# A change to a kernel

A Trainium2 kernel in raw Bass. Each change is traced through the code before it is run; then its result is given, and at the end why.

## The inputs

From the reference program:

~~~python
kernel_name = 'mk_vit_tower_d2_tok_img256_r4_281842'
~~~

The reference program's inputs, by name, type and shape:

~~~text
x: float32 [16, 64, 128, 64]
L0_tok_W: float32 [64, 1152]
L0_attn_qkv_w: float32 [192, 64]
L0_attn_qkv_b: float32 [192]
L0_attn_proj_w: float32 [64, 64]
L0_attn_proj_b: float32 [64]
L0_attn_bias_table: float32 [104]
L0_ffn_route_id: int32 [64]
L0_ffn_Wi: float32 [128, 64]
L0_ffn_bi: float32 [128]
L0_ffn_Wr: float32 [2, 16, 128, 128]
L0_ffn_br: float32 [2, 16, 128]
L0_ffn_Ws: float32 [2, 1, 128, 128]
L0_ffn_bs: float32 [2, 1, 128]
L0_ffn_Wo: float32 [64, 128]
L0_ffn_bo: float32 [64]
L1_attn_qkv_w: float32 [192, 64]
L1_attn_proj_w: float32 [64, 64]
L1_attn_proj_b: float32 [64]
L1_ffn_Wg: float32 [64, 8]
L1_ffn_bg: float32 [8]
L1_ffn_W1: float32 [8, 64, 128]
L1_ffn_b1: float32 [8, 128]
L1_ffn_W2: float32 [8, 128, 64]
L1_ffn_b2: float32 [8, 64]
~~~

## The kernel

This version passes the check below. Parts that the changes do not touch are left out, as marked.

~~~python
from contextlib import ExitStack
import concourse.bass as bass
from concourse import mybir
F32 = mybir.dt.float32
BF16 = mybir.dt.bfloat16
I32 = mybir.dt.int32
ALU = mybir.AluOpType
ACT = mybir.ActivationFunctionType
AX = mybir.AxisListType
B, C, T, V_LEN = 16, 64, 128, 64
N_TOK = 1024
P = 128
JT = N_TOK // P
H, HD = 8, 8
HID = 128
E = 8
G = 4
EPS = 1e-5
PARTS = 3
PROD = PARTS * PARTS * HD
WINDOW = 7
K_MAX = 96
K_NAT = 96
K_ALL = K_MAX + PARTS
UNITS = 16
HEAD_GROUPS = [(0, 1, 2, 3, 4, 5, 6, 7)]
ROWS_H = 0
HEADS = 4
SUPER = 32
SUPERS = 4
N_ACC = SUPERS // 2
LEAD = 14
TURN = 5
RING_USES = SUPER + 1
TILES = 8
ATTN = SUPERS * SUPER
DMA_QK = (PARTS + 1) * PARTS * 16
DMA_MAX = HEADS * 16
N_TILES = 2 * B * ATTN
FAR = 2.0 ** 100
SIDE_BANKS = {
    "TOKA": ((1,), (0,)), "TOKB": ((0,),), "TOKC": ((0,),), "TR": ((0,),), "QK": ((0, 1),), "QV": ((0, 1),),
    "CT": ((0,), (1,)), "OTR": ((0,),), "PROJ": ((0, 1),), "H1": ((0, 1),), "L0": ((0,), (1,)),
    "L1": ((0,), (1,)), "WO": ((0,),), "GATE": ((0, 1),), "MT": ((0,),), "OUT": ((0,),), "FY0": ((1,),),
}
class Lin:
    def __init__(self, k, c):
        self.k, self.c = k, c
    def __add__(self, n):
        return Lin(self.k + n.k, self.c + n.c) if isinstance(n, Lin) else Lin(self.k, self.c + n)
    __radd__ = __add__
    def __sub__(self, n):
        return self + (-n)
    def __mul__(self, n):
        return Lin(self.k * n, self.c * n)
    __rmul__ = __mul__
def side_parts(stages):
    for name, b, *more in stages:
        n = {"RL": 4 * PARTS, "SCR": 1 + PARTS}.get(name, max(len(SIDE_BANKS.get(name, ())), 1))
        for k in range(n):
            yield (name, b, k, k == n - 1, *more)
def buffer_of(a, b):
    if isinstance(b, int):
        if (a, b) == (0, 0):
            return 1
        if (a, b) == (1, B - 1):
            return 0
    return a
def loads_before(a, b):
    if isinstance(b, int):
        if (a, b) == (0, 0):
            return 0
        if (a, b) == (1, B - 1):
            return b
    return b - 1 if a == 0 else b + 1
def tiles_before_free(a, b):
    if a == 0:
        return 0 if isinstance(b, int) and b == 0 else (2 * b - 2) * ATTN
    return 2 * b * ATTN if isinstance(b, int) and b == B - 1 else (2 * b + 1) * ATTN
def side_schedule(r, f1, f2, f3, first=False, last=False):
    at = {n: [] for n in range(2 * ATTN)}
    def put(n, name, b, *more, every=2):
        for k, part in enumerate(side_parts([(name, b, *more)])):
            at[n + every * k].append(part)
    def middle_of(b, n):
        for dn, name, *more in ((0, "CT"), (5, "OTR"), (8, "PROJ", 0), (11, "LN1", "a"),
                                (17, "LN2", "a"), (18, "BO"), (25, "TR", "a"), (28, "H1"), (32, "L0"),
                                (38, "L1"), (44, "WO"), (47, "LN1", "1"), (53, "LN2", "1"),
                                (61, "TR", "1"), (64, "QK", 1), (68, "QV", 1)):
            put(n + dn, name, b, *more)
    def short_middle_of(b, n):
        for dn, name, *more in ((0, "CT"), (4, "OTR"), (6, "PROJ", 0), (8, "LN1", "a"),
                                (12, "LN2", "a"), (12, "BO"), (18, "TR", "a"), (20, "H1"), (22, "L0"),
                                (26, "L1"), (30, "WO"), (32, "LN1", "1"), (36, "LN2", "1"),
                                (42, "TR", "1"), (44, "QK", 1), (46, "QV", 1), (54, "SCR", 1),
                                (54, "VC", 1), (58, "RL", 1)):
            put(n + dn, name, b, *more, every=0 if name in ("SCR", "RL") else 2)
    if first:
        put(0, "ZK", 1)
        short_middle_of(r, 4)
        put(72, "HO0", r + 1)
    else:
        put(2, "SCR", r, 1)
        put(3, "VC", r, 1)
        put(16, "RL", r, 1)
    if f2:
        put(4, "LX", r + 2, 0)
    if f1:
        put(4, "CT", r - 1)
        put(10, "OTR", r - 1)
        put(13, "PROJ", r - 1, 1)
        put(16, "LN1", r - 1, "m")
        put(22, "LN2", r - 1, "m")
        put(30, "TR", r - 1, "m")
        put(33, "GATE", r - 1)
        put(40, "RANK", r - 1)
        put(44, "MT", r - 1)
        put(48, "FW", r - 1)
        for k in range(E + 1):
            put(51 + 3 * k, f"FY{k}", r - 1)
        put(82, "OUT", r - 1)
    if f2:
        put(78, "TOKA", r + 2)
        put(83, "LX", r + 2, 1)
        put(97, "TOKB", r + 2)
        put(102, "TOKC", r + 2)
        put(105, "LN1", r + 2, "0")
        put(111, "LN2", r + 2, "0")
        put(119, "TR", r + 2, "0")
        put(122, "QK", r + 2, 0)
        put(126, "QV", r + 2, 0)
        put(131, "VC", r + 2, 0)
        put(135, "SCR", r + 2, 0)
        put(144, "RL", r + 2, 0)
        put(232, "HO0", r + 2)
    if f3:
        put(96, "WCL", r + 1)
        put(120, "WCA", r + 1)
        if last:
            put(130, "ZK", 0)
            short_middle_of(r + 1, 135)
        else:
            middle_of(r + 1, 133)
    put(150, "HO1", r)
    for parts in at.values():
        banks = [bk for x in parts if x[0] in SIDE_BANKS for bk in SIDE_BANKS[x[0]][x[2]]]
        assert len(banks) == len(set(banks)), parts
    return at
def program_phases():
    start = [("TOKA", 0), ("LX", 0, 1), ("TOKB", 0), ("TOKC", 0), ("LN1", 0, "0"),
             ("LN2", 0, "0"), ("TR", 0, "0"), ("QK", 0, 0), ("QV", 0, 0), ("SCR", 0, 0),
             ("VC", 0, 0), ("RL", 0, 0), ("HO0", 0)]
    first = {n: [] for n in range(ATTN)}
    for n, *stages in ((0, ("LX", 1, 0)), (8, ("TOKA", 1), ("LX", 1, 1)), (16, ("TOKB", 1)),
                       (20, ("TOKC", 1)), (24, ("LN1", 1, "0")), (30, ("LN2", 1, "0")),
                       (38, ("TR", 1, "0")), (44, ("QK", 1, 0), ("WCL", 0)), (50, ("QV", 1, 0)),
                       (54, ("SCR", 1, 0), ("VC", 1, 0)), (62, ("RL", 1, 0)), (80, ("WCA", 0))):
        for k, part in enumerate(side_parts(stages)):
            first[n + 2 * k].append(part)
    ending = side_schedule(B - 1, True, False, False)
    last = {n: [] for n in range(ATTN)}
    end = []
    for n in sorted(ending):
        for x in ending[n]:
            if x[0] in ("SCR", "VC", "RL"):
                continue
            if n < ATTN:
                last[n].append(x)
            else:
                end.append(x)
    f1 = side_schedule(B, True, False, False)
    end += [x for n in sorted(f1) for x in f1[n] if x[0] not in ("SCR", "VC", "RL", "HO1")]
    return [
        ("serial", None, 0, list(side_parts(start))),
        ("first", None, 0, first),
# ... lines 176 to 182 left out
LOOP_FROM, LOOP_TO = 2, B - 2
def side_counts(side, before):
    found, now = {}, dict(before)
    steps = side if isinstance(side, dict) else {0: side}
    for s in sorted(steps):
        for n, (name, _, k, is_last, *_) in enumerate(steps[s]):
            found[s, n] = dict(now)
            if is_last:
                now[name] = now.get(name, 0) + 1
            if name in SIDE_BANKS:
                for bk in SIDE_BANKS[name][k]:
                    now[f"bank{bk}"] = now.get(f"bank{bk}", 0) + 1
    return found, now
NAMES = ["LX", "TOKA", "TOKB", "TOKC", "LN1", "LN2", "TR", "QK", "QV", "SCR", "VC", "RL", "HO0", "HO1",
         "CT", "OTR", "ZK", "PROJ", "BO", "H1", "L0", "L1", "WO", "GATE", "RANK", "MT", "OUT", "WCL", "WCA",
         "bank0", "bank1", "FW"] + [f"FY{k}" for k in range(E + 1)]
def counted_phases():
# ... lines 200 to 224 left out
def before_phase(kind, it):
    if kind == "first":
        return None
    if kind == "last":
        return 1, B - 2
    return (0, 0) if isinstance(it, int) and it == 0 else (1, it - 1)
def tower_kernel(nc, x, w_dft, dft, const, onehot, qk_w, v_w, pw, qk_scale, wi, routed, shared, wo, bo,
                 table, route, wg, w1, b2, w2, out):
    with ExitStack() as ctx:
        def sb(name, shape, dt=F32):
            return ctx.enter_context(nc.sbuf_tensor(name, shape, dt))
        def bank(name):
            return ctx.enter_context(nc.psum_tensor(name, [P, 512], F32))
        def sem(name):
            return ctx.enter_context(nc.semaphore(name))
        QA = [sb(f"q_rows{a}", [K_ALL, H, N_TOK], BF16) for a in (0, 1)]
        KA = [sb(f"k_rows{a}", [K_ALL, H, N_TOK], BF16) for a in (0, 1)]
        VZ = [sb(f"v_padded{a}", [P, JT, H, 32]) for a in (0, 1)]
# ... lines 243 to 245 left out
        mres = sb("max_residue", [P, 2, HEADS, 4])
        mpart = sb("max_parts", [P, 2, HEADS, PARTS, 4], BF16)
        mrow = sb("max_rows", [PARTS * 4 * HEADS, 2, P], BF16)
        acc_sb = sb("acc_sb", [P, N_TOK])
        xt = sb("x_rows", [P, 8, 256])
        xe = sb("x_edge", [P, V_LEN])
# ... lines 252 to 254 left out
        XT = sb("ln_rows", [P, 512])
        Vn = sb("v_natural", [P, JT, 64])
        rec = sb("reciprocals", [P, 2, 4, H])
        OT = sb("attn_or_mask_rows", [P, 512])
        MTf = OT
        WC = sb("group_weights", [P, G, 2, HID + 1])
        WS = sb("shared_weights", [P, 2, HID + 1])
        HE = sb("hidden", [P, E, N_TOK])
        AB, QF = HE[:, 4, :], HE[:, 5, :]
        PT = HE[:, 6:8, :].rearrange("p e n -> p (e n)").bitcast(BF16)[:, 0:PARTS * N_TOK]\
            .rearrange("p (i n) -> p i n", i=PARTS)
        yacc = sb("y_sum", [P, 512])
        gs = sb("gate_scores", [P, JT, E])
# ... lines 268 to 271 left out
        CT = sb("const", [P, P + 200])
# ... lines 273 to 279 left out
        WQK = [sb(f"w_qk{a}", [P, P]) for a in (0, 1)]
        WV = [sb(f"w_v{a}", [P, 64]) for a in (0, 1)]
        WP = [sb(f"w_proj{a}", [P, 64]) for a in (0, 1)]
        scl = sb("qk_scale", [P, 1])
        bqk = [sb(f"b_qk{a}", [P, 1]) for a in (0, 1)]
        bv = [sb(f"b_v{a}", [P, 64]) for a in (0, 1)]
        bp = [sb(f"b_proj{a}", [P, 64]) for a in (0, 1)]
        bi = sb("b_in", [P, 1])
        bg = sb("b_gate", [P, E])
        b1 = sb("b_1", [P, E])
        MS = sb("mask_far", [P, E, HID], BF16)
        WI = sb("w_in", [P, HID])
        WO = sb("w_out", [P, 64])
        bob = sb("b_out", [P, 64])
        WG = sb("w_gate", [P, E])
        W1 = sb("w_1", [P, E, HID])
        W2 = sb("w_2", [P, E, 64])
        B2 = sb("b_2", [P, 64])
        dftc = sb("dft", [18, 16])
        T3 = sb("bias_table", [WINDOW, WINDOW])
        routes = sb("routes", [1, B * G], I32)
        scr = [nc.dram_tensor(f"q_scratch{a}", (PARTS, 64, N_TOK), BF16, kind="Internal").ap()
               for a in (0, 1)]
        scr_k = [nc.dram_tensor(f"k_scratch{a}", (H, PARTS, HD, N_TOK), BF16, kind="Internal").ap()
                 for a in (0, 1)]
        NAT = [bank("nat0"), bank("nat1"), bank("nat2")]
        ST = [bank("st0"), bank("st1")]
        ACC = bank("acc")
        SIDE = [bank("side0"), bank("side1")]
        s_dft = sem("dft_in")
        s_dma, s_dve, s_pool, s_pe, s_act = (sem(n) for n in
                                             ("set_dma", "set_dve", "set_pool", "set_pe", "set_act"))
        nat_ready, nat_free, negm_ready = sem("nat_ready"), sem("nat_free"), sem("negm_ready")
        mchain, parts_ready, keys_clear = sem("mchain"), sem("parts_ready"), sem("keys_clear")
        maxrow_in = [sem("maxrow_in0"), sem("maxrow_in1")]
        st_ready, exp_done, pv_done = sem("st_ready"), sem("exp_done"), sem("pv_done")
        acc_free = sem("acc_free")
        side_full = [sem("side_full0"), sem("side_full1")]
        side_free = [sem("side_free0"), sem("side_free1")]
        x_in, x_used, edge_in, ab_ready = sem("x_in"), sem("x_used"), sem("edge_in"), sem("ab_ready")
        h0n_ready, h1n_ready, ho0, ho1 = sem("h0n_ready"), sem("h1n_ready"), sem("ho0"), sem("ho1")
        ln_d, ln_p, xt_ready, xt_used = sem("ln_d"), sem("ln_p"), sem("xt_ready"), sem("xt_used")
        qk_act, split_p, vn_ready, vc_done = sem("qk_act"), sem("split_p"), sem("vn_ready"), sem("vc_done")
        scr_out = sem("scr_out")
        qk_in = [sem("qk_in0"), sem("qk_in1")]
        tail_d, hres, rec_ready = sem("tail_d"), sem("hres"), sem("rec_ready")
        bo_done, hid_ready, wc_in, wc_ready = sem("bo_done"), sem("hid_ready"), sem("wc_in"), sem("wc_ready")
# ... lines 327 to 331 left out
        PHASES = counted_phases()
        block = ctx.enter_context(nc.Block())
        def counter(reg):
            def at(n):
                if isinstance(n, Lin):
                    if n.k:
                        assert n.k * LOOP_FROM + n.c > 0 and n.k > 0, (n.k, n.c)
                        return reg[0] * n.k + n.c
                    n = n.c
                return max(n, 0)
            return at
        def run_phases(eng, reg, body):
            for kind, it, n0, side, found in PHASES:
                if kind == "loop":
                    with eng.Fori(LOOP_FROM, LOOP_TO) as r:
                        reg[0] = r
                        body("pair", it, n0, side, found)
                else:
                    body(kind, it, n0, side, found)
        def over(n, d):
            return Lin(n.k // d, n.c // d) if isinstance(n, Lin) else n // d
        def n_tiles(kind):
            return 2 * ATTN if kind == "pair" else ATTN
        def vc_index(a, b):
            if a == 1:
                return 2 * b + 3 if isinstance(b, Lin) or b < B - 1 else 2 * b + 2
            return 2 * b if isinstance(b, Lin) or b > 0 else 1
        HALVES = (slice(0, 64), slice(64, P))
        ON = sq
        N_SET_DMA = [0]
        SET_DVE, SET_POOL, SET_PE, SET_ACT = 14, 8, 2, 0
        @block.sync
        def _(eng):
            reg = [None]
            at = counter(reg)
            def alone(_):
                eng.sem_inc(sp_passed, 1)
            n_dma = [0]
            def load(dst, src, done=s_dma):
                eng.dma_start(dst, src).then_inc(done, 16)
                n_dma[0] += 16 if done is s_dma else 0
            def load_x(b, half):
                item = x[b if isinstance(b, int) else reg[0] * b.k + b.c]
                for hh in range(2):
                    eng.dma_start(xt[64 * hh:64 * hh + 64, :, :],
                                  item.rearrange("c (m h j) v -> c m h (j v)", h=2, j=4)
                                  [:, 8 * half:8 * half + 8, hh]).then_inc(x_in, 16)
                if half == 0:
                    for hh in range(2):
                        eng.dma_start(xe[64 * hh:64 * hh + 64, :], item[:, T - 1, :]).then_inc(edge_in, 16)
# ... lines 382 to 388 left out
            for c7 in range(WINDOW):
                load(T3[c7:c7 + 1, :], table[WINDOW - 1 - c7:2 * WINDOW - 1 - c7].unsqueeze(0))
            load(scl[:, :], qk_scale)
            twice = (slice(0, 64), slice(64, P))
            for half in twice:
                load(WI[half, :], wi[0:64])
                load(WG[half, :], wg[0:64])
                load(W1[half, :, :], w1[0:64])
                for a in (0, 1):
                    load(WQK[a][half, :], qk_w[a, 0:64])
                    load(WV[a][half, :], v_w[a, 0:64])
                    for c in range(HEADS):
                        for g in range(2):
                            row, head = half.start + HD * (2 * c + g), HD * (HEADS * g + c)
                            load(WP[a][row:row + HD, :], pw[a, head:head + HD])
            load(WO[:, :], wo)
            load(bob[:, :], bo.unsqueeze(0).to_broadcast([P, 64]))
            load(WS[:, :, :], shared)
            load(W2[:, :, :], w2)
            load(bi[:, :], wi[64].unsqueeze(1))
            load(bg[:, :], wg[64:65].to_broadcast([P, E]))
            for e in range(E):
                load(b1[:, e:e + 1], w1[64, e].unsqueeze(1))
            for a in (0, 1):
                load(bqk[a][:, :], qk_w[a, 64].unsqueeze(1))
                load(bv[a][:, :], v_w[a, 64:65].to_broadcast([P, 64]))
                load(bp[a][:, :], pw[a, 64:65].to_broadcast([P, 64]))
            load(routes[:, :], route.unsqueeze(0))
            N_SET_DMA[0] = n_dma[0]
            eng.wait_ge(s_dve, SET_DVE)
# ... lines 419 to 422 left out
            for a in (1, 0):
                for s in range(PARTS):
                    row = PROD + WINDOW * s
                    load(QA[a][row:row + WINDOW, :, :],
                         hot[0:WINDOW, :].unsqueeze(1).to_broadcast([WINDOW, H, N_TOK]))
                    load(KA[a][row:row + WINDOW, :, :],
                         PT[0:WINDOW, s, :].unsqueeze(1).to_broadcast([WINDOW, H, N_TOK]))
            N_SET_DMA.append(n_dma[0])
            eng.wait_ge(s_dma, n_dma[0])
            def max_dma(kind, it, n0, q, last=False):
                a, b, g, half = super_of(kind, it, q)
                v0 = over(n0, SUPER)
                turn = RING_USES * (v0 + q + 1) + (0 if last else TURN)
                alone(eng.wait_ge(nat_free, at(turn + 1)))
                for hh in range(HEADS):
                    eng.dma_start(QA[buffer_of(a, b)][K_MAX:K_ALL, HEADS * g + hh, half * 512:half * 512 + 512],
                                  mrow[4 * PARTS * hh:4 * PARTS * hh + 4 * PARTS, q % 2, :])\
                        .then_inc(maxrow_in[q % 2], 16)
            def side_stage(stage, n, tile=0):
                name, b, k, _, *more = stage
                if name in ("RL", "SCR") and tile:
                    alone(eng.wait_ge(st_ready, tile))
                if name == "LX":
                    half = more[0]
                    alone(eng.wait_ge(x_used, at(2 * b + half)))
                    load_x(b, half)
                elif name == "SCR":
                    u = buffer_of(more[0], b)
                    if k == 0:
                        alone(eng.wait_ge(split_p, at(4 * (n["SCR"] + 1))))
                        alone(eng.wait_ge(qk_in[u], at(DMA_QK * loads_before(more[0], b))))
                        eng.dma_start(scr[u].rearrange("i p n -> p i n"), PT[0:64, :, :]).then_inc(scr_out, 16)
                    else:
                        eng.dma_start(scr_k[u][:, k - 1], PT[64:P, k - 1, :]).then_inc(scr_out, 16)
                elif name == "RL":
                    a = more[0]
                    u = buffer_of(a, b)
                    if k == 0:
                        alone(eng.wait_ge(scr_out, at(16 * (1 + PARTS) * (n["RL"] + 1))))
                        alone(eng.wait_ge(st_ready, at(tiles_before_free(a, b))))
                        if a == 1 and b in (0, B - 1):
                            alone(eng.wait_ge(keys_clear, 1 if b == 0 else 2))
                    i, j = k // (PARTS + 1), k % (PARTS + 1)
                    if j < PARTS:
                        row = PARTS * HD * i + HD * j
                        eng.dma_start(QA[u][row:row + HD, :, :],
                                      scr[u][i, 0:64, :].rearrange("(h d) n -> d h n", d=HD))\
                            .then_inc(qk_in[u], 16)
                    else:
                        eng.dma_start(KA[u][PARTS * HD * i:PARTS * HD * (i + 1), :, :],
                                      scr_k[u].rearrange("h j d n -> (j d) h n")).then_inc(qk_in[u], 16)
                elif name == "WCL":
                    alone(eng.wait_ge(hid_ready, at(6 * b)))
                    for g in range(G):
                        idx = b * G + g if isinstance(b, int) else reg[0] * (b.k * G) + (b.c * G + g)
                        e = eng.value_load(routes[0:1, bass.ds(idx, 1)], min_val=0, max_val=15)
                        eng.dma_start(WC[:, g, :, :], routed[bass.ds(e, 1)].squeeze(0)).then_inc(wc_in, 16)
                elif name == "OUT":
                    item = b if isinstance(b, int) else reg[0] * b.k + b.c
                    alone(eng.wait_ge(out_ready, at(b + 1)))
                    eng.dma_start(out[item].rearrange("(p j) d -> p j d", j=JT), ot[:, :, :])\
                        .then_inc(out_dma, 16)
            def body(kind, it, n0, side, found):
                if kind == "serial":
                    for k, stage in enumerate(side):
                        side_stage(stage, found[0, k])
                    return
                if kind == "first":
                    max_dma(kind, it, n0, 0)
# ... lines 492 to 502 left out
        def _(eng):
# ... lines 504 to 520 left out
            def side_bank(n, k, use=0, passed=None):
                eng.wait_ge(side_free[k], at(n[f"bank{k}"] + use))
                if passed is not None:
                    eng.sem_inc(passed, 1)
                return SIDE[k]
            def natural(n, rows, w, cols):
                both = side_bank(n, 0), side_bank(n, 1)
                for j in range(4):
                    for par, half in enumerate(HALVES):
                        mm = eng.matmul(both[par][:, j * cols:j * cols + cols], rows[half, j * P:j * P + P],
                                        w[half, :], start=(j == 0), stop=True, skip_group_check=True)
                        if j == 3:
                            mm.then_inc(side_full[par], 1)
            def tok_block(n, dst, cols, rhs):
                for j in range(4):
                    mm = eng.matmul(dst[:, 0:cols], Wf[:, j, :, :].rearrange("p a o -> p (a o)"), rhs(j),
                                    start=(j == 0), stop=(j == 3))
                return mm
            def side_stage(stage, n, tile, slot):
# ... lines 540 to 560 left out
                elif name == "TR":
# ... lines 562 to 567 left out
                    mm.then_inc(side_full[0], 1)
                elif name == "QK":
                    eng.wait_ge(xt_ready, at(n["TR"]))
                    both = side_bank(n, 0), side_bank(n, 1)
# ... lines 572 to 664 left out
            def turn(n0, q, last=False):
                place = 0 if last else TURN
                v = over(n0, SUPER) + q
                eng.wait_ge(parts_ready, at(v))
                eng.wait_ge(nat_free, at(RING_USES * v + place - len(NAT) + 1))
                eng.matmul(NAT[place % len(NAT)][0:PARTS * 4 * HEADS, 0:P],
                           mpart[:, (q - 1) % 2, :, :, :].rearrange("p h i q -> p (h i q)"),
                           ident_b[:, :], start=True, stop=True).then_inc(nat_ready, 1)
            def nat(kind, it, n0, m):
                q, j = m // SUPER, m % SUPER
                a, b, g, half = super_of(kind, it, q)
                u = buffer_of(a, b)
                if q % SUPERS == 0 and j == 0:
                    eng.wait_ge(qk_in[u], at(DMA_QK * (loads_before(a, b) + 1)))
                place = j + (j >= TURN)
                eng.wait_ge(nat_free, at(RING_USES * (over(n0, SUPER) + q) + place - len(NAT) + 1))
                h, c, kh = HEADS * g + j // 8, half * 512 + j % 8 // 2 * P, j % 2
                eng.matmul(NAT[place % len(NAT)][:, :], QA[u][0:K_NAT, h, c:c + P],
                           KA[u][0:K_NAT, h, kh * 512:kh * 512 + 512], start=True, stop=True)\
                    .then_inc(nat_ready, 1)
            def hidden_out(side, found, n, back):
                for name, b, *_ in side.get(n, ()):
                    if name == "FW":
                        eng.wait_ge(he_ready, at(2 * E * (b + 1) - back))
            def scores(kind, it, n0, n, side, found):
# ... lines 690 to 697 left out
                t, h = i // HEADS, HEADS * g + i % HEADS
                eng.matmul(ST[n % 2][:, :], KA[u][0:K_ALL, h, t * P:t * P + P],
                           QA[u][0:K_ALL, h, half * 512:half * 512 + 512], start=True, stop=True)\
                    .then_inc(st_ready, 1)
            def pv(a, b, g, n0, first_tile):
# ... lines 703 to 750 left out
        def _(eng):
# ... lines 752 to 756 left out
            def full(n, k, use=0):
                eng.wait_ge(side_full[k], at(n[f"bank{k}"] + use + 1))
                return SIDE[k]
            by_patch = AB[:, :].rearrange("p (j v n) -> p j v n", j=JT, n=2)
            def by_parity(tile, par):
                return tile.rearrange("p (j a q) -> p a j q", j=4, a=2)[:, par]
            def half_patches(bk, half):
                v = bk[:, :].rearrange("p (m v) -> p m v", m=8)
                eng.activation(by_patch[0:64, :, :, half], v[0:64], ACT.Copy)
                if half == 1:
                    eng.activation(by_patch[64:P, JT - 1, :, 0], v[64:P, 0, :], ACT.Copy)
                return eng.activation(by_patch[64:P, 0:JT - 1, :, half], v[64:P, 1:8, :], ACT.Copy)
            def side_stage(stage, n):
# ... lines 770 to 788 left out
                elif name == "TR":
# ... lines 790 to 793 left out
                    eng.sem_inc(xt_ready, 1)
                elif name == "QK":
                    eng.wait_ge(split_p, at(4 * n["QK"]))
                    eng.wait_ge(y_ready, at(n["FY8"]))
                    for par in range(2):
# ... lines 799 to 828 left out
                            if ll == 0 else \
                            HE[:, 0, :].rearrange("p (j g q) -> p j g q", j=JT, g=G)[:, :, g, :]
                        ins = eng.activation(dst, bk[:, c:c + 256].rearrange("p (j q) -> p j q", j=JT),
                                             ACT.Relu, bias=WC[:, g, ll, HID:HID + 1])
                    ins.then_inc(side_free[k], 1)
                    eng.wait_ge(side_free[k], at(n[f"bank{k}"] + 1))
                    eng.sem_inc(hid_ready, 1)
                elif name == "MT":
                    eng.wait_ge(hres, at(n["PROJ"]))
                    bk = full(n, 0)
                    eng.activation(MTf[:, :], bk[:, :], ACT.Copy)
                    eng.activation(MTb[:, :], bk[:, :], ACT.Copy).then_inc(side_free[0], 1)
                    eng.wait_ge(side_free[0], at(n["bank0"] + 1))
                    eng.sem_inc(mt_ready, 1)
            def hidden(b, n, slot):
                eng.wait_ge(h1n_ready, at(n["WO"]))
                eng.wait_ge(y_ready, at(b))
                eng.wait_ge(h0n_ready, at(n["TOKC"]))
                eng.wait_ge(scr_out, at(16 * (1 + PARTS) * n["QK"]))
                for e in range(E):
                    both = SIDE if e % 2 == 0 else (ST[slot % 2], ST[(slot + 1) % 2])
                    for par in range(2):
                        eng.wait_ge(fw_ready, at(2 * E * b + 2 * e + par + 1))
                        eng.activation(HE[:, e, par * 512:par * 512 + 512], both[par][:, :], ACT.Gelu,
                                       bias=b1[:, e:e + 1]).then_inc(he_ready, 1)
                eng.wait_ge(he_ready, at(2 * E * (b + 1)))
                eng.sem_inc(xt_used, 1)
            def acc_out(half, n0, q):
                if q % SUPERS == 1:
                    eng.wait_ge(tail_d, at(2 * (over(n0, ATTN) + q // SUPERS)))
                eng.wait_ge(pv_done, at(over(n0 + SUPER * (q + 1), HEADS)))
                eng.activation(acc_sb[:, half * 512:half * 512 + 512], ACC[:, :], ACT.Copy)\
                    .then_inc(acc_free, 1)
            def body(kind, it, n0, side, found):
                if kind == "serial":
                    for k, stage in enumerate(side):
                        if stage[0] == "FW":
# ... lines 866 to 888 left out
        def _(eng):
# ... lines 890 to 892 left out
            def step(ins):
                ins.then_inc(s_dve, 1)
                done[0] += 1
                eng.wait_ge(s_dve, done[0])
            for tile in (QA[0], KA[0]):
                ins = eng.memset(tile[64:K_ALL, :, :], 0.0)
            step(ins)
            step(eng.memset(KA[0][K_MAX:K_ALL, :, :], 1.0))
            eng.wait_ge(s_dma, N_SET_DMA[0])
            eng.wait_ge(s_pe, 2)
# ... lines 903 to 918 left out
            for half in HALVES:
                for e in range(E):
                    at_e = slice(half.start, half.start + E)
                    ins = eng.tensor_scalar(MS[at_e, e, :],
                                            ident[at_e, half.start + e:half.start + e + 1].to_broadcast([E, HID]),
                                            FAR, None, ALU.mult)
            step(ins)
# ... lines 926 to 929 left out
            step(ins)
            step(eng.tensor_copy(PT[0:WINDOW, 0, :], biasf))
            step(eng.tensor_tensor(biasf, biasf, PT[0:WINDOW, 0, :], ALU.subtract))
            step(eng.tensor_copy(PT[0:WINDOW, 1, :], biasf))
            step(eng.tensor_tensor(PT[0:WINDOW, 2, :], biasf, PT[0:WINDOW, 1, :], ALU.subtract))
            for ll in range(2):
                ins = eng.tensor_tensor(WS[:, ll, 0:HID], WS[:, ll, 0:HID], ident, ALU.add)
# ... lines 937 to 941 left out
            def full(n, k, use=0):
                eng.wait_ge(side_full[k], at(n[f"bank{k}"] + use + 1))
                return SIDE[k]
            def nat3(bk):
                return bk[:, :].rearrange("p (j c) -> p j c", j=JT)
            def nat4(bk, cols):
                return bk[:, 0:4 * cols].rearrange("p (j c) -> p j c", j=4)
            def passed_both(n):
                for par in range(2):
                    eng.wait_ge(side_free[par], at(n[f"bank{par}"] + 1))
            def side_stage(stage, n):
                name, b, k, is_last, *more = stage
                if name == "ZK":
                    eng.wait_ge(st_ready, ATTN if b == 1 else ATTN * (2 * B - 2))
                    eng.memset(KA[b][64:K_MAX, :, :], 0.0).then_inc(keys_clear, 1)
                elif name == "TOKC":
                    eng.wait_ge(ho0, at(b))
# ... lines 959 to 976 left out
                elif name == "QV":
                    eng.wait_ge(vc_done, at(n["QV"]))
                    for par in range(2):
                        bk = full(n, par)
                        eng.tensor_tensor(Vn[:, par::2, :], nat4(bk, 64),
                                          bv[more[0]][:, :].unsqueeze(1).to_broadcast([P, 4, 64]), ALU.add)\
                            .then_inc(side_free[par], 1)
                    passed_both(n)
                    eng.sem_inc(vn_ready, 1)
                    eng.sem_inc(xt_used, 1)
                elif name == "CT":
                    bk = full(n, k)
                    eng.wait_ge(hres, at(n["CT"]))
                    heads = bk[:, :].rearrange("p (j h d) -> p j h d", j=4, d=16)
                    eng.reciprocal(rec[:, k, :, :], heads[:, :, :, HD:HD + 1].rearrange("p j h o -> p j (h o)"))\
                        .then_inc(rec_ready, 1)
                    eng.wait_ge(rec_ready, at(2 * n["CT"] + k + 1))
                    eng.tensor_tensor(ON[:, 4 * k:4 * k + 4, :].rearrange("p j (h d) -> p j h d", d=HD),
                                      heads[:, :, :, 0:HD],
                                      rec[:, k, :, :].unsqueeze(3).to_broadcast([P, 4, H, HD]), ALU.mult)\
                        .then_inc(side_free[k], 1)
                    eng.wait_ge(side_free[k], at(n[f"bank{k}"] + 1))
# ... lines 999 to 1015 left out
                elif name == "GATE":
                    eng.wait_ge(xt_ready, at(n["TR"]))
                    for par in range(2):
                        bk = full(n, par)
                        eng.tensor_tensor(gs[:, par::2, :], nat4(bk, E),
                                          bg[:, :].unsqueeze(1).to_broadcast([P, 4, E]), ALU.add)\
                            .then_inc(side_free[par], 1)
                    passed_both(n)
                    eng.sem_inc(gate_d, 2)
                    other = gs[:, :, :].unsqueeze(2).to_broadcast([P, JT, E, E])
                    own = gs[:, :, :].unsqueeze(3).to_broadcast([P, JT, E, E])
                    for tile, op in ((xc, ALU.is_ge), (sq, ALU.is_gt)):
                        eng.tensor_tensor(tile[:, :, :].rearrange("p j (e f) -> p j e f", e=E),
# ... lines 1029 to 1049 left out
            def rows_out(n0, q, last=False):
                place = 0 if last else TURN
                use = RING_USES * (over(n0, SUPER) + q) + place
                eng.wait_ge(maxrow_in[(q - 1) % 2], at(DMA_MAX * (over(n0, 2 * SUPER) + (q - 1) // 2)))
                eng.wait_ge(nat_ready, at(use + 1))
                eng.tensor_copy(mrow[:, (q - 1) % 2, :], NAT[place % len(NAT)][0:PARTS * 4 * HEADS, 0:P])\
                    .then_inc(nat_free, 1)
            def reduce_tile(n0, m):
                q, j = m // SUPER, m % SUPER
                place = j + (j >= TURN)
                eng.wait_ge(nat_ready, at(RING_USES * (over(n0, SUPER) + q) + place + 1))
                if j == 0:
                    eng.wait_ge(negm_ready, at(over(n0, SUPER) + q - 1))
                eng.tensor_reduce(mx[:, q % 2, j // 8, j % 8 // 2, j % 2:j % 2 + 1], NAT[place % len(NAT)][:, :],
                                  AX.X, ALU.max).then_inc(nat_free, 1)
            def super_max(n0, q):
                v = over(n0, SUPER) + q
                eng.wait_ge(nat_free, at(RING_USES * (v + 1)))
                eng.wait_ge(parts_ready, at(v - 1))
                eng.tensor_reduce(neg_max[:, q % 2, :, :], mx[:, q % 2, :, :, :], AX.X, ALU.max, negate=True)\
                    .then_inc(negm_ready, 1)
            def body(kind, it, n0, side, found):
# ... lines 1072 to 1095 left out
        def _(eng):
            reg = [None]
            at = counter(reg)
            def alone(_):
                eng.sem_inc(pool_passed, 1)
            n_set = [0]
            def clear(ap, value=0.0):
                eng.memset(ap, value).then_inc(s_pool, 1)
                n_set[0] += 1
                eng.wait_ge(s_pool, n_set[0])
            clear(MS[:, :, :])
            clear(QA[1][64:K_ALL, :, :])
            clear(KA[1][64:K_MAX, :, :])
            clear(KA[1][K_MAX:K_ALL, :, :], 1.0)
            for a in (0, 1):
                clear(VZ[a][:, :, :, :])
            clear(B2[:, :])
            for a in (0, 1):
                for g in range(2):
                    ins = eng.memset(VZ[a][:, :, HEADS * g:HEADS * g + HEADS, 16 * g + HD:16 * g + HD + 1], 1.0)
            ins.then_inc(s_pool, 1)
            eng.wait_ge(s_pool, SET_POOL)
            eng.wait_ge(s_dma, N_SET_DMA[1])
            def wide(col):
                return ln_s[:, col, :].unsqueeze(2).to_broadcast([P, JT, 64])
            def side_stage(stage, n):
                name, b, _, is_last, *more = stage
# ... lines 1123 to 1131 left out
                        .then_inc(ln_p, 1)
                    alone(eng.wait_ge(ln_p, at(k6 + 1)))
                    eng.tensor_tensor(xc[:, :, :], src[:, :, :], wide(1), ALU.subtract).then_inc(ln_p, 1)
                    alone(eng.wait_ge(ln_p, at(k6 + 2)))
                    eng.tensor_tensor(sq[:, :, :], xc[:, :, :], xc[:, :, :], ALU.mult).then_inc(ln_p, 1)
                elif name == "LN2":
                    k6 = 6 * n["LN2"]
                    alone(eng.wait_ge(ln_d, at(2 * n["LN2"] + 2)))
                    eng.tensor_scalar(ln_s[:, 3, :], ln_s[:, 2, :], 1.0 / 64, EPS, ALU.mult, ALU.add)\
                        .then_inc(ln_p, 1)
                    alone(eng.wait_ge(ln_p, at(k6 + 4)))
                    eng.tensor_tensor(ln_s[:, 4, :], ln_s[:, 3, :], half_pow, ALU.pow).then_inc(ln_p, 1)
                    alone(eng.wait_ge(ln_p, at(k6 + 5)))
                    eng.tensor_tensor(xc[:, :, :], xc[:, :, :], wide(4), ALU.mult).then_inc(ln_p, 1)
                elif name == "QK":
                    q = n["QK"]
                    for par in range(2):
                        alone(eng.wait_ge(side_free[par], at(n[f"bank{par}"] + 1)))
                    alone(eng.wait_ge(scr_out, at(16 * (1 + PARTS) * q)))
                    eng.tensor_scalar(PT[:, 0, :], QF[:, :], 1.0, 0.0, ALU.mult, ALU.add).then_inc(split_p, 1)
                    alone(eng.wait_ge(split_p, at(4 * q + 1)))
                    eng.tensor_tensor(QF[:, :], QF[:, :], PT[:, 0, :], ALU.subtract).then_inc(split_p, 1)
                    alone(eng.wait_ge(split_p, at(4 * q + 2)))
                    eng.tensor_scalar(PT[:, 1, :], QF[:, :], 1.0, 0.0, ALU.mult, ALU.add).then_inc(split_p, 1)
                    alone(eng.wait_ge(split_p, at(4 * q + 3)))
                    eng.tensor_tensor(PT[:, 2, :], QF[:, :], PT[:, 1, :], ALU.subtract).then_inc(split_p, 1)
                elif name == "VC":
                    a = more[0]
                    alone(eng.wait_ge(vn_ready, at(n["VC"] + 1)))
                    alone(eng.wait_ge(pv_done, at(over(tiles_before_free(a, b), HEADS))))
                    for g in range(2):
                        heads = slice(HEADS * g, HEADS * g + HEADS)
                        ins = eng.tensor_copy(VZ[buffer_of(a, b)][:, :, heads, 16 * g:16 * g + HD],
                                              Vn[:, :, :].rearrange("p j (h d) -> p j h d", d=HD)[:, :, heads, :])
                    ins.then_inc(vc_done, 1)
                elif name == "HO0":
                    alone(eng.wait_ge(h1n_ready, at(b)))
                    alone(eng.wait_ge(h0n_ready, at(b + 1)))
                    eng.tensor_tensor(h0c[:, :, :], h0n[:, :, :],
                                      bp[0][:, :].unsqueeze(1).to_broadcast([P, JT, 64]), ALU.add)\
                        .then_inc(ho0, 1)
                elif name == "HO1":
                    alone(eng.wait_ge(out_ready, at(b)))
                    alone(eng.wait_ge(h1n_ready, at(b + 1)))
                    eng.tensor_tensor(h1c[:, :, :], h1n[:, :, :],
                                      bp[1][:, :].unsqueeze(1).to_broadcast([P, JT, 64]), ALU.add)\
                        .then_inc(ho1, 1)
                elif name == "BO":
                    eng.tensor_tensor(h0c[:, :, :], h0c[:, :, :],
                                      bob[:, :].unsqueeze(1).to_broadcast([P, JT, 64]), ALU.add)\
                        .then_inc(bo_done, 1)
                elif name == "WCA":
                    alone(eng.wait_ge(wc_in, at(16 * G * (b + 1))))
                    for g in range(G):
                        ins = eng.tensor_tensor(WC[:, g, :, :], WC[:, g, :, :], WS[:, :, :], ALU.add)
                    ins.then_inc(wc_ready, 1)
                elif name == "GATE":
                    for m, (tile, tri) in enumerate(((xc, low), (sq, upp))):
                        alone(eng.wait_ge(gate_d, at(6 * b + 3 + m)))
                        eng.tensor_tensor(tile[:, :, :], tile[:, :, :],
                                          tri.unsqueeze(1).to_broadcast([P, JT, 64]), ALU.mult)\
                            .then_inc(gate_p, 1)
                    alone(eng.wait_ge(gate_p, at(3 * b + 2)))
                    eng.tensor_tensor(xc[:, :, :], xc[:, :, :], sq[:, :, :], ALU.add).then_inc(gate_p, 1)
            def split_max(n0, q):
                v = over(n0, SUPER) + q
                alone(eng.wait_ge(negm_ready, at(v + 1)))
                alone(eng.wait_ge(nat_ready, at(RING_USES * (v - 1) + TURN + 1)))
                p, nm, rs = mpart[:, q % 2], neg_max[:, q % 2, :, :], mres[:, q % 2, :, :]
                eng.tensor_scalar(p[:, :, 0, :], nm, 1.0, 0.0, ALU.mult, ALU.add).then_inc(mchain, 1)
                alone(eng.wait_ge(mchain, at(3 * v + 1)))
                eng.tensor_tensor(rs, nm, p[:, :, 0, :], ALU.subtract).then_inc(mchain, 1)
                alone(eng.wait_ge(mchain, at(3 * v + 2)))
                eng.tensor_scalar(p[:, :, 1, :], rs, 1.0, 0.0, ALU.mult, ALU.add).then_inc(mchain, 1)
                alone(eng.wait_ge(mchain, at(3 * v + 3)))
                eng.tensor_tensor(p[:, :, 2, :], rs, p[:, :, 1, :], ALU.subtract).then_inc(parts_ready, 1)
# ... lines 1208 to 1222 left out
def kernel(**inputs):
# ... lines 1224 to 1228 left out
    f = np.float32
    def rows(*parts, n=P):
        m = np.concatenate([np.asarray(p, f).reshape(-1, p.shape[-1]) for p in parts])
        return np.concatenate([m, np.zeros((n - m.shape[0], m.shape[1]), f)])
# ... lines 1233 to 1241 left out
    for g, heads in enumerate(HEAD_GROUPS):
        for pos, h in enumerate(heads):
            for c in range(4):
                for d in range(HD):
                    comb[g, 32 * c + ROWS_H * pos + d, HD * h + d] = 1
                    comb[g, 32 * c + ROWS_H * pos + HD, 64 + HD * h + d] = 1
    e, o = np.arange(E)[:, None], np.arange(E)[None, :]
    low, upp = (o < e).astype(f).ravel(), (o > e).astype(f).ravel()
# ... lines 1250 to 1253 left out
    arrays["const"] = np.concatenate(
        [eye, *comb, np.tile(low, (P, 1)), np.tile(upp, (P, 1)), eye[:, 0:64] + eye[:, 64:128],
         np.full((P, 8), -0.5, f), sel.reshape(P, -1)], axis=1)
    arrays["qk_scale"] = np.concatenate([np.full((64, 1), HD ** -0.5, f), np.ones((64, 1), f)])
    qkv, qkvb, qkv1 = inp["L0_attn_qkv_w"].T, inp["L0_attn_qkv_b"][None, :], inp["L1_attn_qkv_w"].T
    arrays["qk_w"] = np.stack([rows(qkv[:, 0:128], qkvb[:, 0:128]), rows(qkv1[:, 0:128])])
    arrays["v_w"] = np.stack([rows(qkv[:, 128:], qkvb[:, 128:]), rows(qkv1[:, 128:])])
    arrays["pw"] = np.stack([rows(inp[f"L{a}_attn_proj_w"].T, inp[f"L{a}_attn_proj_b"][None, :])
                             for a in (0, 1)])
    arrays["wi"] = rows(inp["L0_ffn_Wi"].T, inp["L0_ffn_bi"][None, :])
    wr = np.concatenate([inp["L0_ffn_Wr"].transpose(1, 3, 0, 2),
                         inp["L0_ffn_br"].transpose(1, 2, 0)[..., None]], axis=3)
# ... lines 1266 to 1271 left out
    arrays["route"] = inp["L0_ffn_route_id"]
    arrays["wg"] = rows(inp["L1_ffn_Wg"], inp["L1_ffn_bg"][None, :])
    w1 = np.concatenate([inp["L1_ffn_W1"].transpose(1, 0, 2), inp["L1_ffn_b1"][None]])
    arrays["w1"] = np.concatenate([w1, np.zeros((P - 65, E, HID), f)])
    arrays["b2"] = rows(inp["L1_ffn_b2"])
    arrays["w2"] = inp["L1_ffn_W2"].transpose(1, 0, 2)
    arrays = {k: np.ascontiguousarray(v) for k, v in arrays.items()}
    nc = _bacc.Bacc("TRN2", target_bir_lowering=False, num_devices=1)
    aps = {k: nc.dram_tensor(f"in_{k}", v.shape, _mybir.dt.from_np(v.dtype), kind="ExternalInput").ap()
           for k, v in arrays.items()}
    result = nc.dram_tensor("out_h", (B, N_TOK, 64), F32, kind="ExternalOutput").ap()
# ... lines 1283 to 1286 left out
~~~

## The check

Each version is built for the chip and then run in the instruction-level simulator with its race detector on. The run must end, and the outputs must be finite and agree with the reference within bounds. A version can fail by a data race, a semaphore race, a deadlock, NaN or inf, wrong values, a read of memory that it has not written, or a refusal by the build. The simulator fills memory that was never written with NaN and refuses most reads of bytes that still belong to an earlier tile.

## Change 1, to the kernel above

~~~diff
--- before.py
+++ after.py
@@ -34,7 +34,7 @@
 RING_USES = SUPER + 1
 TILES = 8
 ATTN = SUPERS * SUPER
-DMA_QK = (PARTS + 1) * PARTS * 16
+DMA_QK = 2 * PARTS * 16
 DMA_MAX = HEADS * 16
 N_TILES = 2 * B * ATTN
 FAR = 2.0 ** 100
@@ -56,7 +56,7 @@
     __rmul__ = __mul__
 def side_parts(stages):
     for name, b, *more in stages:
-        n = {"RL": 4 * PARTS, "SCR": 1 + PARTS}.get(name, max(len(SIDE_BANKS.get(name, ())), 1))
+        n = {"RL": 2 * PARTS, "SCR": 2 * PARTS}.get(name, max(len(SIDE_BANKS.get(name, ())), 1))
         for k in range(n):
             yield (name, b, k, k == n - 1, *more)
 def buffer_of(a, b):
@@ -298,9 +298,9 @@
         dftc = sb("dft", [18, 16])
         T3 = sb("bias_table", [WINDOW, WINDOW])
         routes = sb("routes", [1, B * G], I32)
-        scr = [nc.dram_tensor(f"q_scratch{a}", (PARTS, 64, N_TOK), BF16, kind="Internal").ap()
+        scr = [nc.dram_tensor(f"q_scratch{a}", (PARTS, HD, H, N_TOK), BF16, kind="Internal").ap()
                for a in (0, 1)]
-        scr_k = [nc.dram_tensor(f"k_scratch{a}", (H, PARTS, HD, N_TOK), BF16, kind="Internal").ap()
+        scr_k = [nc.dram_tensor(f"k_scratch{a}", (PARTS, HD, H, N_TOK), BF16, kind="Internal").ap()
                  for a in (0, 1)]
         NAT = [bank("nat0"), bank("nat1"), bank("nat2")]
         ST = [bank("st0"), bank("st1")]
@@ -451,26 +451,26 @@
                     if k == 0:
                         alone(eng.wait_ge(split_p, at(4 * (n["SCR"] + 1))))
                         alone(eng.wait_ge(qk_in[u], at(DMA_QK * loads_before(more[0], b))))
-                        eng.dma_start(scr[u].rearrange("i p n -> p i n"), PT[0:64, :, :]).then_inc(scr_out, 16)
-                    else:
-                        eng.dma_start(scr_k[u][:, k - 1], PT[64:P, k - 1, :]).then_inc(scr_out, 16)
+                    rows, i = (scr, scr_k)[k // PARTS][u], k % PARTS
+                    eng.dma_start(rows[i].rearrange("d h n -> h d n"), PT[64 * (k // PARTS):64 * (k // PARTS) + 64, i, :])\
+                        .then_inc(scr_out, 16)
                 elif name == "RL":
                     a = more[0]
                     u = buffer_of(a, b)
                     if k == 0:
-                        alone(eng.wait_ge(scr_out, at(16 * (1 + PARTS) * (n["RL"] + 1))))
+                        alone(eng.wait_ge(scr_out, at(16 * 2 * PARTS * (n["RL"] + 1))))
                         alone(eng.wait_ge(st_ready, at(tiles_before_free(a, b))))
                         if a == 1 and b in (0, B - 1):
                             alone(eng.wait_ge(keys_clear, 1 if b == 0 else 2))
-                    i, j = k // (PARTS + 1), k % (PARTS + 1)
-                    if j < PARTS:
-                        row = PARTS * HD * i + HD * j
-                        eng.dma_start(QA[u][row:row + HD, :, :],
-                                      scr[u][i, 0:64, :].rearrange("(h d) n -> d h n", d=HD))\
-                            .then_inc(qk_in[u], 16)
+                    i = k // 2
+                    rows = slice(PARTS * HD * i, PARTS * HD * (i + 1))
+                    if k % 2 == 0:
+                        eng.dma_start(QA[u][rows, :, :],
+                                      scr[u][i].rearrange("d h n -> d (h n)").unsqueeze(0)
+                                      .to_broadcast([PARTS, HD, H * N_TOK])).then_inc(qk_in[u], 16)
                     else:
-                        eng.dma_start(KA[u][PARTS * HD * i:PARTS * HD * (i + 1), :, :],
-                                      scr_k[u].rearrange("h j d n -> (j d) h n")).then_inc(qk_in[u], 16)
+                        eng.dma_start(KA[u][rows, :, :],
+                                      scr_k[u].rearrange("j d h n -> (j d) (h n)")).then_inc(qk_in[u], 16)
                 elif name == "WCL":
                     alone(eng.wait_ge(hid_ready, at(6 * b)))
                     for g in range(G):
@@ -844,7 +844,7 @@
                 eng.wait_ge(h1n_ready, at(n["WO"]))
                 eng.wait_ge(y_ready, at(b))
                 eng.wait_ge(h0n_ready, at(n["TOKC"]))
-                eng.wait_ge(scr_out, at(16 * (1 + PARTS) * n["QK"]))
+                eng.wait_ge(scr_out, at(16 * 2 * PARTS * n["QK"]))
                 for e in range(E):
                     both = SIDE if e % 2 == 0 else (ST[slot % 2], ST[(slot + 1) % 2])
                     for par in range(2):
@@ -1147,7 +1147,7 @@
                     q = n["QK"]
                     for par in range(2):
                         alone(eng.wait_ge(side_free[par], at(n[f"bank{par}"] + 1)))
-                    alone(eng.wait_ge(scr_out, at(16 * (1 + PARTS) * q)))
+                    alone(eng.wait_ge(scr_out, at(16 * 2 * PARTS * q)))
                     eng.tensor_scalar(PT[:, 0, :], QF[:, :], 1.0, 0.0, ALU.mult, ALU.add).then_inc(split_p, 1)
                     alone(eng.wait_ge(split_p, at(4 * q + 1)))
                     eng.tensor_tensor(QF[:, :], QF[:, :], PT[:, 0, :], ALU.subtract).then_inc(split_p, 1)
~~~

### Trace

1. The diff, in its order.
- `DMA_QK`: (3+1)·3·16 = 192 becomes 2·3·16 = 96; it feeds waits on `qk_in`.
- `side_parts`: RL goes from 12 parts to 6, SCR from 4 to 6. The steps they occupy change as well.
- `scr`, `scr_k`: both become `(PARTS, HD, H, N_TOK)` in DRAM.
- Sync SCR: six stores, three from `PT[0:64]` and three from `PT[64:128]`, each adding 16 to `scr_out`.
- Sync RL: per i, one broadcast load into `QA` and one load into `KA`, each adding 16 to `qk_in[u]`; the k = 0 wait is now 96·(n+1) on `scr_out`.
- `hidden` on the scalar engine and QK on Pool: waits of 64·n become 96·n on `scr_out`.

2. Do the semaphore totals agree? RL issues one DMA per part: 6·16 = 96 = `DMA_QK`. SCR has 6 DMAs of 16: 96 = `16 * 2 * PARTS`. The three printed waits on `scr_out` (RL, `hidden`, Pool QK) all use 96. The SCR k = 0 wait and the `nat` wait use `DMA_QK`, and both follow. Totals agree.

3. Does SCR store the right bytes? `rows, i = (scr, scr_k)[k // PARTS][u], k % PARTS` gives k = 0,1,2 → scr, i = 0,1,2 from partitions 0:64, and k = 3,4,5 → scr_k, i = 0,1,2 from 64:128. The destination `rows[i].rearrange("d h n -> h d n")` is (8, 8, 1024), so partition 8h+d lands at [d, h, :]. The source is (64, 1024). The removed K store had this same shape pair, (H, HD, N) against (64, N), so the form is one the builder took. The partition dimension is dim 0 on the SBUF side, and the rows are contiguous. All 192 written DRAM rows per tensor are distinct.

4. Does RL for Q put the same values in place? For i = 0 `rows` is 0:24. The source is [8, 8192] repeated 3 times, so row 8j+d holds scr[i, d, (h n)], matching the old row `PARTS * HD * i + HD * j` with `(h d) n -> d h n`. For i = 2 rows are 48:72 = PROD, so the bias rows from 72 up are untouched. Elements: 24·8·1024 = 196608 and 3·8·8192 = 196608. A source may repeat. The destination names each element once and has its partitions in dim 0. Whether the builder balances (24, 8, 1024) against (3, 8, 8192) is not printed, though step 3's store already had unequal ranks with equal counts.

5. RL for K: `"j d h n -> (j d) (h n)"` has j stride 65536, d stride 8192, and merges to [24, 8192]. Row 8j+d holds part j, as before. The values agree.

6. When do the SCR parts run relative to RL? On sync, RL k = 0 blocks the queue until `scr_out` reaches the whole set, so all six SCR stores have to be issued before it. Serial: `start` lists SCR then RL, and `side_parts(start)` yields SCR 0..5, then VC, then RL. Six stores give 96; RL has n["RL"] = 0 and waits for 96. Passes.

7. Phase "first": the entry `(54, ("SCR", 1, 0), ("VC", 1, 0))` is laid out by `first[n + 2 * k].append(part)`. With six parts SCR takes steps 54, 56, 58, 60, 62, 64 and VC moves to 66. Formerly SCR took 54 to 60 and VC 62. The next entry `(62, ("RL", 1, 0))` puts RL parts at 62, 64, 66, 68, 70, 72. Step 62 now holds [SCR k=4, RL k=0] and step 64 holds [SCR k=5, RL k=1].

8. Is the RL k = 0 wait met at step 62? After the serial phase n["RL"] = 1, since `side_counts` counts a stage at its last part. `alone(eng.wait_ge(scr_out, at(16 * 2 * PARTS * (n["RL"] + 1))))` asks for 192. Stores issued before it: 6 serial and SCR k = 0..4, which is 11, giving 176. The twelfth store, SCR k = 5, stands at step 64, behind this wait on the same sync instruction stream. Does another queue add to `scr_out`? The printed increments are all in sync's SCR branch. The wait for 192 cannot be met.

9. Could the sync body visit steps otherwise? The part of `body` after `max_dma(kind, it, n0, 0)` is left out. `side_counts` walks `sorted(steps)`, and `side_stage` takes a `tile` it waits for with `st_ready`, so the steps are meant to run ascending. An order that visited step 64 before 62 would contradict those counts. In the old layout the last SCR store was at 60, before RL at 62, so the margin was one step.

10. The same in the pairs: `put(135, "SCR", r + 2, 0)` with every=2 gives 135, 137, 139, 141, 143, 145, and `put(144, "RL", r + 2, 0)` starts at 144. The sixth store lies at 145, behind the RL wait. The old last store was at 141. A second place with the same cycle.

11. Remaining placements. `put(2, "SCR", r, 1)` gives 2..12 with RL at 16: closes. `short_middle_of` uses every=0 for SCR at n+54 and RL at n+58: closes. For SCR itself, item 1 of block 0 has `buffer_of` 0 and `loads_before` 0, so its `qk_in` wait is for 0 and passes.

12. What does the stall catch? Sync stops in "first" at step 62. Item 1's RL never issues, so `qk_in[0]` stays at 0 and the tensor engine's wait on it for item 1, block 0 at 96 never passes. The later `max_dma` loads on sync stop too, so `maxrow_in` does not advance and the score chain stalls. No engine finishes.

13. Could anything fail before it? In the serial phase SCR waits `split_p` for 4, RL waits for the full 96, and the stores write disjoint DRAM rows. Pool QK for item 1 waits 96·1 before rewriting `PT`, which the serial stores meet in full. No race shows in those lines. A build refusal of the broadcast load's ranks stays possible but has no support in the code.

14. Weighing: the cycle at steps 62/64 of phase "first" holds on every schedule, because it lies within one in-order stream; the pairs' 144/145 would come later. The left-out `body`, `counted_phases` and lines of `program_phases` might order or assert something else, which is a small risk. The forecast is a hang: sync waits for `scr_out` ≥ 192 while only 176 can arrive.

Verdict before the run: it deadlocks (chance of passing: 3 in 100).

### Result

The version deadlocked.

~~~text
DeadlockException: Deadlock detected!
simulate(): machine quiescent with 6 timeline(s) still parked — deadlock:
  Core 0: SP waits for an instruction of its own.
  Core 0: SP is stuck at I-274 (EventSemaphore, just before kernel.py:468): scr_out (Sem138) is 176 and must be >= 192. SP I-278 (DMACopy, kernel.py:455) would add 16, but comes 3 instructions after this wait, on the same engine; 180 more instructions would add to it.
  Core 0: ACT is stuck at I-30452 (Activation, kernel.py:876): st_ready (Sem114) is 83 and must be >= 84. PE I-4108 (Matmult, kernel.py:699) would add 1, but comes 2 instructions after I-4105, where PE is stuck; 4012 more instructions would add to it.
  Core 0: PL is stuck at I-53025 (EventSemaphore, just before kernel.py:1201): negm_ready (Sem108) is 4 and must be >= 5. DVE I-42256 (TensorReduce, kernel.py:1069) would add 1, but comes 36 instructions after I-42187, where DVE is stuck; 123 more instructions would add to it.
  Core 0: DVE is stuck at I-42187 (EventSemaphore, just before kernel.py:1063): nat_ready (Sem106) is 132 and must be >= 133. PE I-4106 (Matmult, kernel.py:682) would add 1, but comes 1 instruction after I-4105, where PE is stuck; 4092 more instructions would add to it.
  Core 0: PE is stuck at I-4105 (EventSemaphore, just before kernel.py:682): qk_in0 (Sem139) is 0 and must be >= 96. SP I-277 (DMACopy, kernel.py:468) would add 16, but comes 2 instructions after I-274, where SP is stuck; 95 more instructions would add to it.
~~~

## Trying a fix

Step 8 found it: SP I-274 waits at line 468 for scr_out 192 with 176 counted, and I-278 (line 455), the sixth store, stands behind it. Steps 62/64 and, by step 10, 144/145 need RL after all six SCR parts; moving RL keeps the new DMA layout.

~~~diff
--- before.py
+++ after.py
@@ -132,5 +132,5 @@
         put(131, "VC", r + 2, 0)
         put(135, "SCR", r + 2, 0)
-        put(144, "RL", r + 2, 0)
+        put(148, "RL", r + 2, 0)
         put(232, "HO0", r + 2)
     if f3:
@@ -155,5 +155,5 @@
                        (20, ("TOKC", 1)), (24, ("LN1", 1, "0")), (30, ("LN2", 1, "0")),
                        (38, ("TR", 1, "0")), (44, ("QK", 1, 0), ("WCL", 0)), (50, ("QV", 1, 0)),
-                       (54, ("SCR", 1, 0), ("VC", 1, 0)), (62, ("RL", 1, 0)), (80, ("WCA", 0))):
+                       (54, ("SCR", 1, 0), ("VC", 1, 0)), (66, ("RL", 1, 0)), (80, ("WCA", 0))):
         for k, part in enumerate(side_parts(stages)):
             first[n + 2 * k].append(part)
~~~

In the first phase the SCR stores end at 64 and RL runs from 66 to 76; in the pairs they end at 145 and RL runs from 148 to 158. Both waits then follow every store they count. RL still ends earlier than the old twelve parts, at 84 and 166, so the nat loads should be in time. The main risk is a later fault that the early deadlock hid, in the pairs or in the values. Chance of passing: 88 in 100.

The patched version passed the check.

The pass bears out the cause: with RL at 66 the wait for 192 follows the store that it lacked, and six stores and six loads stay. The move to 148 cures the pair's 144/145 by the code, provided that the left-out lines of `body` visit the pair's steps in ascending order, though no run tested that hunk alone; 146 would already follow the store at 145. Given up is an RL start four steps earlier. The patched version was not run on a chip.

## Why change 1 failed

A wait must not precede, on one instruction stream, an increment that it needs. This comes from the code and the message; the Trainium skill's DMA page says that a semaphore wait happens on the issuing sequencer before dispatch, so a chip would hang too (not run). Before the change, four SCR parts ended at 60 and 141, ahead of RL at 62 and 144; only that hand-written spacing protected the wait.

The trace in hindsight. Steps 7 and 8 decided it, and step 10 the second place. Step 9 is loose where it says "the margin was one step": the old last store was at 60 and RL at 62, two steps apart with one free step between. Steps 9 and 14 left a doubt about the unprinted `body`; the message settles it for phase "first", since I-278 comes 3 instructions after I-274. Step 13's doubt about the build refusing the broadcast load is settled: the program reached the simulator, and the patched version keeps that load and passes. Step 12's stall of PE at `qk_in0` is also confirmed. The message names no wait on `maxrow_in`: the scores stopped behind PE's wait on `qk_in0`. The place named in step 10 was not reached by the failing run; in the patched version RL starts there at 148.

To carry over. When a change alters how many parts a hand-scheduled stage has, recompute the step of its last part at every placement, and check that a wait for the full count on the same in-order stream comes after that part in program order.
